# A change to a kernel

A Trainium2 kernel in raw Bass for eight cores. Each change is traced through the code before it is run; then its result is given, and at the end why.

## The inputs

The reference program's inputs, by name, type and shape, before any split over the cores:

~~~text
L0_attn_a_x: float32 [2, 2048, 256]
L0_attn_a_wq: float32 [256, 48]
L0_attn_a_wk: float32 [256, 48]
L0_attn_a_wv: float32 [256, 256]
L0_attn_a_wo: float32 [256, 256]
L0_attn_a_head_dirs: float32 [16, 3]
L0_attn_a_scale: float32 [1]
L0_attn_b_w_qkv: float32 [768, 256]
L0_attn_b_b_qkv: float32 [768]
L0_attn_b_w_out: float32 [256, 256]
L0_attn_b_b_out: float32 [256]
L0_ffn_router_w: float32 [256, 8]
L0_ffn_router_b: float32 [8]
L0_ffn_expert_w: float32 [8, 256, 256]
L0_ffn_expert_b: float32 [8, 256]
~~~

## The kernel

This version passes the check below. Parts that the changes do not touch are left out, as marked.

~~~python
from contextlib import ExitStack
import numpy as np
import concourse.bass as bass
from concourse import mybir
F32 = mybir.dt.float32
BF16 = mybir.dt.bfloat16
ALU = mybir.AluOpType
ACT = mybir.ActivationFunctionType
AX = mybir.AxisListType.X
ds = bass.ds
P = 128
N_CORES = 8
B, T, C, H = 2, 2048, 256, 16
HD = C // H
KC = C // P
NT = T // P
CH = 4
NCH = NT // CH
CW = CH * P
NE = 8
CORES_PER_BATCH = N_CORES // B
OWN = T // CORES_PER_BATCH
OWN_TILES = OWN // P
CHUNK_STEPS = 3
LN_EPS = 1e-5
MASKED = -1e30
BANK = 512
A_TERMS = [(0, 0), (0, 1), (0, 2), (1, 0), (1, 1), (2, 0)]
A_D = 4
A_ROWS = A_D * len(A_TERMS)
A_K = A_ROWS + 3
LAG = 3
RING1, RING2 = 3, 3
TURN_OUT_AT, TURN_MAX_AT = 2, 6
NORMALISE_AT = 14
CLIP = 1.0 - 1e-7
POWER = -3.2
# ... lines 38 to 43 stand in the diff
        self.eng, self.sem, self.base, self.n = eng, sem, base, 0
    def __call__(self, ins):
        self.n += 1
        ins.then_inc(self.sem, 1)
        self.eng.wait_ge(self.sem, self.base + self.n)
def hybrid_kernel(nc, io):
    with ExitStack() as whole:
        def sb(name, shape, dt=F32, ctx=whole):
            return ctx.enter_context(nc.sbuf_tensor(name, shape, dt))
        def ps(name, shape, dt=F32, ctx=whole):
            return ctx.enter_context(nc.psum_tensor(name, shape, dt))
        VO = sb("VO", [P, H, NT, HD])
        STATS = sb("STATS", [P, 2, NT])
        MEAN, RS = STATS[:, 0, :], STATS[:, 1, :]
        identf = sb("identf", [P, P])
        X = sb("X", [P, NT, C])
        own_out = X[:, CH:CH + OWN_TILES, :]
        parts_a = {s: nc.dram_tensor(f"parts_a_{s}", [H, len(A_TERMS), A_D, T], BF16).ap() for s in "qk"}
        parts_b = {s: nc.dram_tensor(f"parts_b_{s}", [H, 3, HD, T], BF16).ap() for s in "qk"}
        def stats_scratch(name, ctx):
            return (sb(name + "_moments", [P, CH, 6], ctx=ctx), sb(name + "_meanvar", [P, CH, 2], ctx=ctx),
                    sb(name + "_wait_word", [P, 1], ctx=ctx))
        def chunk_stats(link, n, scratch):
            moments, meanvar, word = scratch
            nc.vector.memset(word[:], 0.0)
            for t in range(CH):
                last = nc.vector.bn_stats(moments[:, t, :], X[:, ds(n * CH + t, 1), :].rearrange("p a n -> p (a n)"))
            link(last)
            nc.vector.memset(word[:], 0.0)
            for t in range(CH):
                last = nc.vector.bn_aggr(meanvar[:, t, :], moments[:, t, :])
            link(last)
            nc.vector.tensor_scalar(MEAN[:, ds(n * CH, CH)], meanvar[:, :, 0], 1.0, None, ALU.mult)
            link(nc.vector.tensor_scalar(RS[:, ds(n * CH, CH)], meanvar[:, :, 1], LN_EPS, None, ALU.add))
        def normalise_tile(out, tile):
            return nc.vector.tensor_scalar(out, X[:, ds(tile, 1), :].rearrange("p a n -> p (a n)"),
                                           MEAN[:, ds(tile, 1)], RS[:, ds(tile, 1)], ALU.subtract, ALU.mult)
        def rstd_stage(name):
            with ExitStack() as ctx:
                rooted = ctx.enter_context(nc.semaphore(name + "_rooted"))
                with nc.Block() as block:
                    @block.scalar
                    def _(act):
                        nc.scalar.activation(RS[:], RS[:], ACT.Sqrt).then_inc(rooted, 1)
                    @block.vector
                    def _(dve):
                        dve.wait_ge(rooted, 1)
                        nc.vector.reciprocal(RS[:], RS[:])
        def load_stage():
            with ExitStack() as ctx:
                st = stats_scratch("ld", ctx)
                x_in = [ctx.enter_context(nc.semaphore(f"x_in{c}")) for c in range(NCH)]
                consts_in = ctx.enter_context(nc.semaphore("consts_in"))
                steps = ctx.enter_context(nc.semaphore("ld_steps"))
                with nc.Block() as block:
                    @block.sync
                    def _(sp):
                        for c in range(NCH):
                            sp.dma_start(X[:, c * CH:(c + 1) * CH, :],
                                         io["x"][c * CW:(c + 1) * CW].rearrange("(t p) c -> p t c", p=P)).then_inc(x_in[c], 16)
                        sp.dma_start(identf[:], io["ident"]).then_inc(consts_in, 16)
                        sp.wait_ge(consts_in, 16)
                    @block.vector
                    def _(dve):
                        for c in range(NCH):
                            dve.wait_ge(x_in[c], 16)
                            chunk_stats(Linked(dve, steps, c * CHUNK_STEPS), c, st)
        def project_a_stage():
            with ExitStack() as ctx:
                def sem(name):
                    return ctx.enter_context(nc.semaphore("pa_" + name))
                wqk = sb("pa_wqk", [P, KC, 112], ctx=ctx)
                wv = sb("pa_wv", [P, KC, C], ctx=ctx)
                spread = sb("pa_spread", [112, P], ctx=ctx)
                qscale = sb("pa_qscale", [P, 1], ctx=ctx)
                xn = sb("pa_xn", [P, CH, C], ctx=ctx)
                xnT = [sb(f"pa_xnT{i}", [P, KC, CW], ctx=ctx) for i in range(2)]
                qk3 = sb("pa_qk3", [112, CW], ctx=ctx)
# ... lines 122 to 223 left out
        def attention_a_stage():
            units1 = [(i, c, min(c + BANK, (i + 1) * P)) for i in range(NT) for c in range(0, (i + 1) * P, BANK)]
            units2 = [(i, max(i * P, c), c + BANK) for i in range(NT) for c in range(0, T, BANK) if c + BANK > i * P]
            n1, n2 = len(units1), len(units2)
            pt_bufs = 4
            with ExitStack() as ctx:
                def sem(name):
                    return ctx.enter_context(nc.semaphore("aa_" + name))
# ... lines 232 to 236 left out
                vst = [sb(f"aa_vst{i}", [P, NT, 32], ctx=ctx) for i in range(2)]
# ... lines 238 to 240 left out
                pmax = sb("aa_pmax", [P, CH, NT], ctx=ctx)
                negmax = sb("aa_negmax", [P, NT], ctx=ctx)
                mrest = sb("aa_mrest", [P, NT], ctx=ctx)
                mparts = sb("aa_mparts", [P, P], BF16, ctx=ctx)
                zeros = sb("aa_zeros", [P, NT], ctx=ctx)
                word = sb("aa_word", [P, 1], ctx=ctx)
                mrow = sb("aa_mrow", [3 * NT, P], BF16, ctx=ctx)
# ... lines 248 to 274 left out
                with nc.Block() as block:
# ... lines 276 to 310 left out
                    def _(dve):
                        link = Linked(dve, clear_steps)
                        for stack in q1 + k1:
                            nc.vector.memset(stack[:].bitcast(mybir.dt.uint32), 0)
                        for v in vst:
                            link(nc.vector.memset(v[:], 0.0))
                            nc.vector.memset(v[:, :, HD], 1.0)
# ... lines 318 to 323 left out
                        def normalise(head):
                            dve.wait_ge(u_turned, head + 1)
                            nc.vector.reciprocal(rsum[:], u_view[:, :, :, HD]).then_inc(summed, 1)
                            dve.wait_ge(summed, head + 1)
                            nc.vector.tensor_tensor(head_out(head), u_view[:, :, :, 0:HD],
                                                    rsum[:].unsqueeze(3).broadcast_to([P, CH, CH, HD]),
                                                    ALU.mult).then_inc(normalised, 1)
                        def maxima(head, before=None):
# ... lines 332 to 342 left out
                            steps(nc.vector.tensor_scalar(negmax[:], pmax[:, 0, :], -1.0, None, ALU.mult))
# ... lines 344 to 354 left out
                    def _(pool):
# ... lines 356 to 363 left out
                        def copy_values(head, par):
                            src = VO[:, ds(head, 1), :, :].rearrange("p a t d -> p (a t) d")
                            nc.gpsimd.tensor_copy(vst[par][:, :, 0:HD], src).then_inc(v_copied, 1)
                        def split_max(head):
                            pool.wait_ge(max_steps, head * max_links + max_links)
                            pool.wait_ge(m_turned, head)
                            high, mid, low = (mparts[:, i * NT:(i + 1) * NT] for i in range(3))
# ... lines 371 to 379 left out
                        def step(s, par, half):
                            if has_head(s, 1):
                                if not at_first(s):
                                    pool.wait_ge(pv_done, s * NT)
# ... lines 384 to 389 left out
                    def _(act):
                        def copy_acc(head):
                            act.wait_ge(pv_done, head * NT + NT)
                            act.wait_ge(u_turned, head)
                            nc.scalar.activation(u[:], acc[:], ACT.Copy).then_inc(acc_copied, 1)
                        def copy_max_row(head):
                            act.wait_ge(m_turned, head + 1)
                            act.wait_ge(m_in, head * 16)
                            nc.scalar.activation(mrow[:], psM[0:3 * NT, :], ACT.Copy).then_inc(m_row, 1)
                        copy_max_row(0)
                        def step(s, par, half):
                            for n, (i, c0, c1) in enumerate(units2):
# ... lines 402 to 406 left out
                                if not (at_first(s) and i < pt_bufs):
                                    act.wait_ge(pv_done, s * NT + (i + 1 - pt_bufs))
# ... lines 409 to 414 left out
                    def _(pe):
# ... lines 416 to 423 left out
                        def scores1(head, par, n):
                            i, c0, c1 = units1[n]
                            number = head * n1 + n
                            if number >= RING1:
                                pe.wait_ge(taken1, number - RING1 + 1)
                            out = ps1[number % RING1][:, 0:c1 - c0]
                            mask = (out[:, c1 - c0 - P:], 0) if c1 == (i + 1) * P else None
                            masked(out, q1[par][:, i * P:(i + 1) * P], k1[par][:, c0:c1], mask).then_inc(ready1, 1)
                        def scores2(head, par, n):
                            i, c0, c1 = units2[n]
                            number = head * n2 + n
                            if number >= RING2:
                                pe.wait_ge(exped, number - RING2 + 1)
                            out = ps2[number % RING2][:, c0 - (c1 - BANK):]
                            mask = (out[:, 0:P], 1) if c0 == i * P else None
                            masked(out, k2[par][:, i * P:(i + 1) * P], q2[par][:, c0:c1], mask).then_inc(ready2, 1)
                        def product(head, par, i):
# ... lines 441 to 445 left out
                            for j in range(CH):
                                mm = times_values(acc, j, vst[par][:, i, :], pt[i % pt_bufs][:], i, (i == 0, i == NT - CH + j))
# ... lines 448 to 463 left out
                        def step(s, par, half):
# ... lines 465 to 467 left out
                            for m, (i, c0, c1) in enumerate(units2):
                                columns += c1 - c0
                                share = n1 * columns // sum(b - a for _, a, b in units2) if has_head(s, 2) else 0
# ... lines 471 to 491 left out
                            for i in range(NT - LAG, NT):
# ... lines 493 to 496 left out
        def out_project_stage(name, w_name, b_name, load_next, n_chunks):
            with ExitStack() as ctx:
                def sem(n):
                    return ctx.enter_context(nc.semaphore(f"{name}_{n}"))
# ... lines 501 to 511 left out
                with nc.Block() as block:
# ... lines 513 to 557 left out
                    def _(dve):
# ... lines 559 to 564 left out
                        def back(c):
                            link = Linked(dve, stat_steps, c * (CHUNK_STEPS + (1 if b_name else 0)))
                            x_chunk = X[:, c * CH:(c + 1) * CH, :]
                            if b_name:
                                link(nc.vector.tensor_tensor(x_chunk, x_chunk, bias[:].unsqueeze(1).broadcast_to([P, CH, C]), ALU.add))
# ... lines 570 to 572 left out
                            chunk_stats(link, c, st)
# ... lines 574 to 594 left out
        def ffn_stage(name, weights, n_chunks, stats_after):
            ew, eb, rw, rb, countdown, w_in = weights
            HALF = NE // 2
            with ExitStack() as ctx:
                def sem(n):
                    return ctx.enter_context(nc.semaphore(f"{name}_{n}"))
# ... lines 601 to 628 left out
                with nc.Block() as block:
                    @block.scalar
                    def _(act):
# ... lines 632 to 634 left out
                        def chunk(n, par, more):
# ... lines 636 to 639 left out
                            if more:
# ... lines 641 to 645 left out
                    def _(pe):
# ... lines 647 to 663 left out
                        def chunk(n, par, more):
# ... lines 665 to 681 left out
                            for u in range(3, units):
                                if u == 5 and more:
# ... lines 684 to 689 left out
                    def _(dve):
# ... lines 691 to 695 left out
                        def route(n):
                            link = Linked(dve, router_steps, n * router_links)
                            dve.wait_ge(logits_ready, n + 1)
                            link(nc.vector.tensor_tensor(logit[:], psL, over_tokens(rb[:]), ALU.add))
                            link(nc.vector.tensor_reduce(top[:], logit[:], AX, ALU.max))
                            nc.vector.tensor_tensor(logit[:], logit[:], over_experts(top[:]), ALU.subtract).then_inc(shifted, 1)
                            dve.wait_ge(exped, n + 1)
                            link(nc.vector.tensor_reduce(total[:], prob[:], AX, ALU.add))
                            link(nc.vector.reciprocal(total[:], total[:]))
                            link(nc.vector.tensor_tensor(prob[:], prob[:], over_experts(total[:]), ALU.mult))
                            link(nc.vector.tensor_reduce(top[:], prob[:], AX, ALU.max))
                            link(nc.vector.tensor_tensor(hit[:], prob[:], over_experts(top[:]), ALU.is_equal))
                            link(nc.vector.tensor_tensor(hit[:], hit[:], over_tokens(countdown[:]), ALU.mult))
                            link(nc.vector.tensor_reduce(top[:], hit[:], AX, ALU.max))
                            link(nc.vector.tensor_tensor(hit[:], hit[:], over_experts(top[:]), ALU.is_equal))
                            nc.vector.tensor_tensor(gate[:], hit[:], prob[:], ALU.mult).then_inc(gated, 1)
                            dve.wait_ge(gated, n + 1)
                        def chunk(n, more):
                            route(n)
                            link = Linked(dve, x_steps, n * x_links)
                            for u in range(units):
                                t, half = u // 2, u % 2
                                if u == 2:
                                    dve.wait_ge(bias_ready, n + 1)
                                    x_chunk = X[:, ds(n * CH, CH), :]
                                    link(nc.vector.tensor_tensor(x_chunk, psB[:], x_chunk, ALU.add))
                                dve.wait_ge(e_ready, n * units + (u + 1))
                                x_tile = X[:, ds(n * CH + t, 1), :].rearrange("p a n -> p (a n)")
                                for e in range(HALF):
                                    g = half * HALF + e
                                    link(nc.vector.scalar_tensor_tensor(x_tile, psE[u % 2][:, e, :], gate[:, t, g:g + 1],
                                                                        x_tile, ALU.mult, ALU.add))
                                if u == 3 and more:
                                    normalise(n + 1)
                            if stats_after:
                                chunk_stats(link, n, st)
# ... lines 732 to 734 left out
        def project_b_stage():
            with ExitStack() as ctx:
                def sem(name):
                    return ctx.enter_context(nc.semaphore("pb_" + name))
# ... lines 739 to 761 left out
                with nc.Block() as block:
# ... lines 763 to 824 left out
                                        last = nc.tensor.matmul(psV[:, t, :], xnT[:, k, t * P:(t + 1) * P], w[:, k, 2 * C:3 * C],
                                                                start=(k == 0), stop=(k == KC - 1))
                                last.then_inc(v_ready, 1)
                            else:
                                turn_units(back, back % 2)
                        def turn_units(n, par):
                            pe.wait_ge(unit_ready, n + 1)
                            pe.wait_ge(rested, n)
                            for blk in range(HB):
                                for t in range(CH):
                                    last = nc.tensor.transpose(psR[:, blk, t * P:(t + 1) * P], qk[par][:, t, blk * P:(blk + 1) * P], identf[:])
                            last.then_inc(unit_turned, 1)
                        batches(pe, beside)
                    @block.vector
                    def _(dve):
                        dve.wait_ge(w_in, 32)
                        def beside(front, back):
                            if front is not None:
                                n = front
                                dve.wait_ge(turned, n)
                                for t in range(CH):
                                    normalise_tile(xn[:, t, :], n * CH + t).then_inc(normed, 1)
                            if back is not None:
                                m = back
                                unit_vectors(m, qk[back % 2])
                            if front is not None:
                                dve.wait_ge(unit_turned, max(front - 1, 0))
                                for t in range(CH):
                                    dve.wait_ge(qk_ready, n * CH + (t + 1))
                                    nc.vector.tensor_tensor(qk[front % 2][:, t, :], psQK[t % 2][:], bias[:, 0:2 * C], ALU.add).then_inc(qk_taken, 1)
                            if back is not None:
                                dve.wait_ge(high, m + 1)
                                dve.wait_ge(low, m)
                                nc.vector.tensor_tensor(rest[:], psR[:], part[0][:], ALU.subtract).then_inc(rested, 1)
                            if front is not None:
                                dve.wait_ge(v_ready, n + 1)
                                for t in range(CH):
                                    dst = VO[:, :, front * CH + t, :]
                                    nc.vector.tensor_tensor(dst, psV[:, t, :].rearrange("p (h d) -> p h d", h=H),
                                                            bias[:, 2 * C:].rearrange("p (h d) -> p h d", h=H), ALU.add).then_inc(v_taken, 1)
                        def unit_vectors(n, qk):
                            link = Linked(dve, norm_steps, n * 2)
                            dve.wait_ge(squared, n + 1)
                            dve.wait_ge(unit_ready, n)
                            nc.vector.tensor_reduce(norm[:], square[:].rearrange("p t (h d) -> p (t h) d", d=HD), AX, ALU.add).then_inc(summed, 1)
                            dve.wait_ge(rooted, n + 1)
                            link(nc.vector.tensor_scalar(norm[:], norm[:], 1e-12, None, ALU.max))
                            link(nc.vector.reciprocal(norm[:], norm[:]))
                            qk_heads = qk[:].rearrange("p t (h d) -> p (t h) d", d=HD)
                            nc.vector.tensor_tensor(qk_heads, qk_heads, norm[:].unsqueeze(2).broadcast_to([P, CH * 2 * H, HD]),
                                                    ALU.mult).then_inc(unit_ready, 1)
                        batches(dve, beside)
        def attention_b_stage():
            UNIT = 2 * BANK
            per_tile, per_pair = T // UNIT, 2 * T // UNIT
            n_units = NT * per_tile
            q_runs = [(0, 3), (1, 2), (2, 1)]
            k_runs = [3, 2, 1]
            K1 = HD * sum(terms for _, terms in q_runs)
            K2 = K1 + 1
            bank_parts = [(tile, c) for tile in BY_PE for c in range(0, T, BANK)]
            runs = [tiles for p in range(PAIRS) for tiles in [[i for i in (2 * p, 2 * p + 1) if i not in BY_PE]] if tiles]
            run_of = {i: r for r, tiles in enumerate(runs) for i in tiles}
            run_after = {p: [r for r, tiles in enumerate(runs) if tiles[0] // 2 == p] for p in range(PAIRS)}
            n_runs, n_bank_parts = len(runs), len(bank_parts)
            with ExitStack() as ctx:
                def sem(name):
                    return ctx.enter_context(nc.semaphore("ab_" + name))
                f = sb("ab_f", [P, NT, T], ctx=ctx)
                spare = [X[:, NT // 2 + CH * i:NT // 2 + CH * (i + 1), :].rearrange("p t c -> p (t c)").bitcast(BF16) for i in range(2)]
                qs = [sb("ab_qs", [P, T], BF16, ctx=ctx)[:], spare[0]]
                ks = [sb("ab_ks", [P, T], BF16, ctx=ctx)[:], spare[1]]
                neg = sb("ab_neg", [P, NT, T], mybir.dt.uint8, ctx=ctx)
                two = sb("ab_two", [P, P], mybir.dt.uint8, ctx=ctx)
                minus_one = sb("ab_minus_one", [P, P], BF16, ctx=ctx)
                per_right = sb("ab_per_right", [P, P], ctx=ctx)
                vst = sb("ab_vst", [P, NT, 32], ctx=ctx)
# ... lines 902 to 918 stand in the diff
                logged, part_logged = sem("logged"), sem("part_logged")
# ... lines 920 to 928 stand in the diff
                    return f[:, first:last + 1, :].rearrange("p a t -> p (a t)")
                with nc.Block() as block:
                    @block.sync
                    def _(sp):
                        def load(head):
                            row = 0
                            for part, terms in q_runs:
                                src = parts_b["q"][head:head + 1, part].broadcast_to([terms, HD, T])
                                sp.dma_start(qs[head % 2][row:row + terms * HD, :], src).then_inc(stacks_in[head % 2], 16)
                                row += terms * HD
                            row = 0
                            for terms in k_runs:
                                src = parts_b["k"][head:head + 1, 0:terms].rearrange("a e d t -> (a e d) t")
                                sp.dma_start(ks[head % 2][row:row + terms * HD, :], src).then_inc(stacks_in[head % 2], 16)
                                row += terms * HD
                        sp.wait_ge(cleared, 2)
                        load(0)
                        load(1)
                        for h in range(2, H):
                            sp.wait_ge(c_ready, number(h - 1, "cosines", 0))
                            load(h)
                    @block.tensor
                    def _(pe):
                        def unit(head, kind, n):
                            if number(head, kind, n) >= PSC:
                                before = n - PSC if n >= PSC else max(m for m in range(n_units) if m % PSC == n) - n_units
                                pe.wait_ge(c_taken, number(head, kind, before) + 1)
                            out = psC[n % PSC]
                            i, q0 = n // per_tile, n % per_tile * UNIT
                            rows = K1 if kind == "cosines" else K2
                            for c in range(0, UNIT, BANK):
                                last = nc.tensor.matmul(out[:, c:c + BANK], ks[head % 2][0:rows, i * P:(i + 1) * P],
                                                        qs[head % 2][0:rows, q0 + c:q0 + c + BANK], start=True, stop=kind == "cosines")
                            if kind == "numerators":
                                for c in range(0, UNIT, BANK):
                                    last = nc.tensor.matmul(out[:, c:c + BANK], two8, neg8[:, i, q0 + c:q0 + c + BANK],
                                                            start=False, stop=True)
                            last.then_inc(c_ready, 1)
                        def cosines(head, p, some=range(per_pair)):
                            if p == 0:
                                pe.wait_ge(stacks_in[head % 2], (head // 2 + 1) * n_loads)
# ... lines 970 to 976 stand in the diff
                            if k >= n_bank_parts:
                                return
                            i, c = bank_parts[k]
                            pe.wait_ge(arctaned, head * PAIRS + i // 2 + 1)
                            pe.wait_ge(part_logged, head * n_bank_parts + k)
                            nc.tensor.matmul(psX[:], per_right[:], f[:, i, c:c + BANK], start=True, stop=False)
                            nc.tensor.matmul(psX[:], minus_one[:], neg8[:, i, c:c + BANK], start=False,
                                             stop=True).then_inc(part_ready, 1)
                        def products(head, p):
                            if p == 0:
                                pe.wait_ge(acc_copied, head)
                            pe.wait_ge(scaled, head * PAIRS + p + 1)
                            for i in (2 * p, 2 * p + 1):
                                for j in range(OWN_TILES):
                                    last = nc.tensor.matmul(sums[32 * j:32 * j + 32, 0, :], vst[:, i, :], f[:, i, j * P:(j + 1) * P],
                                                            start=(i == 0), stop=(i == NT - 1), skip_group_check=True)
                            last.then_inc(pv_done, 1)
                        for p in range(PAIRS):
# ... lines 995 to 1012 stand in the diff
                    @block.vector
                    def _(dve):
                        nc.vector.memset(vst[:], 0.0).then_inc(cleared, 1)
                        dve.wait_ge(cleared, 1)
                        nc.vector.memset(vst[:, :, HD + 1], 1.0)
                        for stack in ks:
                            nc.vector.memset(stack[K1:K1 + 32, :], -1.0)
                        for stack in qs:
                            nc.vector.memset(stack[K1:K1 + 32, :], 1.0)
                        nc.vector.tensor_scalar(minus_one[:], identf[:], -1.0, None, ALU.mult)
                        nc.vector.tensor_scalar(per_right[:], identf[:], 2.0 / float(np.pi), None, ALU.mult)
                        nc.vector.tensor_scalar(two[:], identf[:], TWO8, None, ALU.mult).then_inc(cleared, 1)
                        def clip_cosines(head, p):
                            if head > 0:
                                dve.wait_ge(pv_done, (head - 1) * PAIRS + p + 1)
                            for n in range(p * per_pair, (p + 1) * per_pair):
                                dve.wait_ge(c_ready, number(head, "cosines", n) + 1)
                                nc.vector.tensor_scalar(place_of(n), psC[n % PSC][:], CLIP, -CLIP, ALU.min, ALU.max).then_inc(c_taken, 1)
# ... lines 1031 to 1037 stand in the diff
                                dve.wait_ge(c_ready, number(head, "numerators", n) + 1)
                                nc.vector.tensor_tensor(place_of(n), psC[n % PSC][:], place_of(n), ALU.mult).then_inc(c_taken, 1)
                        def half_angles(head, run):
                            first, last = runs[run][0], runs[run][-1]
                            dve.wait_ge(arctaned, head * PAIRS + first // 2 + 1)
                            tiles = f[:, first:last + 1, :]
                            nc.vector.scalar_tensor_tensor(tiles, neg[:, first:last + 1, :], float(np.pi) / 2 / ONE8, tiles,
                                                           ALU.mult, ALU.subtract).then_inc(halved, 1)
                        def scale_values(head, p):
# ... lines 1047 to 1054 stand in the diff
                            dve.wait_ge(pv_done, (head + 1) * PAIRS)
                            dve.wait_ge(u_turned, head)
                            nc.vector.tensor_copy(u[:], acc).then_inc(acc_copied, 1)
                        def normalise(head):
                            link = Linked(dve, out_steps, head * out_links)
                            dve.wait_ge(u_turned, head + 1)
                            link(nc.vector.tensor_scalar(least[:], u_view[:, :, HD + 1], 1e-12, None, ALU.mult))
                            link(nc.vector.tensor_tensor(rsum[:], u_view[:, :, HD], least[:], ALU.max))
                            link(nc.vector.reciprocal(rsum[:], rsum[:]))
                            link(nc.vector.tensor_tensor(own_out[:, :, head * HD:(head + 1) * HD], u_view[:, :, 0:HD],
                                                         rsum[:].unsqueeze(2).broadcast_to([P, OWN_TILES, HD]), ALU.mult))
                        for p in range(PAIRS):
                            clip_cosines(0, p)
                            pair_signs(0, p)
                        for h in range(H):
                            more = h + 1 < H
                            for p in range(PAIRS):
                                tangents(h, p)
                                if p == 0 and h > 0:
                                    normalise(h - 1)
                            for run in range(n_runs):
                                half_angles(h, run)
# ... lines 1077 to 1085 stand in the diff
                        normalise(H - 1)
                    @block.gpsimd
# ... lines 1088 to 1094 stand in the diff
                    def _(act):
                        def root_pair(head, p):
                            pair = flat(2 * p, 2 * p + 1)
# ... lines 1098 to 1104 stand in the diff
                        def log_run(head, run):
                            tiles = flat(runs[run][0], runs[run][-1])
                            act.wait_ge(halved, head * n_runs + run + 1)
                            nc.scalar.activation(tiles, tiles, ACT.Ln, bias=1.0, scale=2.0).then_inc(logged, 1)
                        def log_part(head, k):
                            if k >= n_bank_parts:
                                return
                            i, c = bank_parts[k]
                            act.wait_ge(part_ready, head * n_bank_parts + k + 1)
                            nc.scalar.activation(f[:, i, c:c + BANK], psX[:], ACT.Ln, bias=1.0,
                                                 scale=-float(np.pi)).then_inc(part_logged, 1)
                        def power(head, i):
                            if i in BY_PE:
                                act.wait_ge(part_logged, head * n_bank_parts + (BY_PE.index(i) + 1) * T // BANK)
                            else:
                                act.wait_ge(logged, head * n_runs + run_of[i] + 1)
                            nc.scalar.activation(f[:, i, :], f[:, i, :], ACT.Exp, scale=POWER,
                                                 accum_out=ncol[:, i:i + 1]).then_inc(f_ready, 1)
                        for h in range(H):
                            for p in range(PAIRS):
                                root_pair(h, p)
                            for p in range(PAIRS):
                                act.wait_ge(c_taken, number(h, "numerators", (p + 1) * per_pair))
                                nc.scalar.activation(flat(2 * p, 2 * p + 1), flat(2 * p, 2 * p + 1), ACT.Arctan).then_inc(arctaned, 1)
                            nc.scalar.preload_act_table_set("natural_log_exp_and_others")
                            for run in run_after[0]:
                                log_run(h, run)
                            log_part(h, 0)
                            for p in range(PAIRS):
                                power(h, 2 * p)
                                log_part(h, 3 * p + 1)
                                if p == PAIRS - 1:
                                    log_part(h, 3 * p + 2)
                                power(h, 2 * p + 1)
                                if p < PAIRS - 1:
                                    log_part(h, 3 * p + 2)
                                    for run in run_after[p + 1]:
                                        log_run(h, run)
                                    log_part(h, 3 * p + 3)
        def own_first_stage():
            with ExitStack() as ctx:
                kept = sb("of_kept", [P, CH, C], ctx=ctx)
                kept_stats = sb("of_kept_stats", [P, 2, CH], ctx=ctx)
                own = sb("of_own", [P, NCH], mybir.dt.int32, ctx=ctx)
                own_in = ctx.enter_context(nc.semaphore("of_own_in"))
                steps = ctx.enter_context(nc.semaphore("of_steps"))
                with nc.Block() as block:
                    @block.sync
                    def _(sp):
                        sp.dma_start(own[:], io["own"]).then_inc(own_in, 16)
                    @block.vector
                    def _(dve):
                        def chunk(c):
                            return X[:, c * CH:(c + 1) * CH, :].rearrange("p t n -> p (t n)"), STATS[:, :, c * CH:(c + 1) * CH]
                        first, first_stats = chunk(0)
                        link = Linked(dve, steps)
                        nc.vector.tensor_copy(kept_stats[:], first_stats)
                        link(nc.vector.tensor_copy(kept[:].rearrange("p t n -> p (t n)"), first))
                        dve.wait_ge(own_in, 16)
                        for c in range(1, NCH):
                            rows, stats = chunk(c)
                            mine = own[:, c:c + 1]
                            nc.vector.copy_predicated(first_stats, mine.unsqueeze(2).broadcast_to([P, 2, CH]), stats)
                            link(nc.vector.copy_predicated(first, mine.broadcast_to([P, CW * C // P]), rows))
                            nc.vector.copy_predicated(stats, mine.unsqueeze(2).broadcast_to([P, 2, CH]), kept_stats[:])
                            link(nc.vector.copy_predicated(rows, mine.broadcast_to([P, CW * C // P]), kept[:].rearrange("p t n -> p (t n)")))
        def out_project_and_ffn(out_name, w_name, b_name, ln_name, ffn_name, n_chunks, stats_after):
            with ExitStack() as ctx:
                weights, load = ffn_weights(ffn_name, ctx)
                out_project_stage(out_name, w_name, b_name, load, n_chunks)
                rstd_stage(ln_name)
                ffn_stage(ffn_name, weights, n_chunks, stats_after)
        load_stage()
        rstd_stage("ln1")
        project_a_stage()
        attention_a_stage()
        out_project_and_ffn("oa", "wo", None, "ln2", "f1", NCH, True)
# ... lines 1182 to 1222 left out
    for core in range(N_CORES):
# ... lines 1224 to 1241 left out
~~~

## The check

Each version is built for the chip and then run in the instruction-level simulator with its race detector on. The run must end, and the outputs must be finite and agree with the reference within bounds. A version can fail by a data race, a semaphore race, a deadlock, NaN or inf, wrong values, a read of memory that it has not written, or a refusal by the build. The simulator fills memory that was never written with NaN and refuses most reads of bytes that still belong to an earlier tile. The race detector takes semaphore waits and drains, with what follows from them, as order. Queue order serves between TensorE's matmuls and transposes, except in the row-tile case below; on another engine it does not order a compute instruction's write after an earlier compute instruction's read, whatever the distance. It also counts as data races, when nothing orders them, two engines on one PSUM bank and 32-partition quadrant, reads included; two matmuls from different row tiles of one tiling mode into one bank and quadrant; and two Pool instructions in which different Q7 cores both read or both write the same 16 partitions, the cores being counted from each operand's start partition. A wait on an engine's compute instruction covers its earlier compute instructions. Most reads of SBUF or PSUM bytes last written under another tensor's name are refused, padding included.

## Change 1, to the kernel above

~~~diff
--- before.py
+++ after.py
@@ -38,6 +38,7 @@
 PAIRS = NT // 2
 BY_PE = (5, 7, 9, 11, 13, 15)
 PSC = 3
+POOL_SIGNS = (2, 3, 4, 5, 6)
 ONE8, TWO8 = 0x38, 0x40
 class Linked:
     def __init__(self, eng, sem, base=0):
@@ -902,17 +903,18 @@
                 u = sb("ab_u", [P, P], ctx=ctx)
                 least = sb("ab_least", [P, OWN_TILES], ctx=ctx)
                 rsum = sb("ab_rsum", [P, OWN_TILES], ctx=ctx)
+                ncol = sb("ab_ncol", [P, NT], ctx=ctx)
                 psC = [ps(f"ab_psC{i}", [P, UNIT], ctx=ctx) for i in range(PSC)]
                 psX = ps("ab_psX", [P, BANK], ctx=ctx)
                 sums = ps("ab_sums", [P, 4, P], ctx=ctx)
                 acc, psT = sums[:, 0, :], sums[:, 1, :]
-                ncol, rcol = sums[:, 2, 0:NT], sums[:, 3, 0:NT]
+                rcol = sums[:, 2, 0:NT]
                 u_view = psT.rearrange("p (j e) -> p j e", j=OWN_TILES)
                 two8 = two[:].bitcast(mybir.dt.float8e4)
                 neg8 = neg[:].bitcast(mybir.dt.float8e4)
                 cleared, stacks_in = sem("cleared"), [sem("stacks_in0"), sem("stacks_in1")]
                 c_ready, c_taken = sem("c_ready"), sem("c_taken")
-                neg_ready = sem("neg_ready")
+                dve_neg_ready, pool_neg_ready = sem("dve_neg_ready"), sem("pool_neg_ready")
                 squared, first_squared = sem("squared"), sem("first_squared")
                 rooted, arctaned = sem("rooted"), sem("arctaned")
                 halved, part_ready = sem("halved"), sem("part_ready")
@@ -920,9 +922,15 @@
                 f_ready = sem("f_ready")
                 scale_steps, scaled, pv_done = sem("scale_steps"), sem("scaled"), sem("pv_done")
                 acc_copied, u_turned, out_steps = sem("acc_copied"), sem("u_turned"), sem("out_steps")
-                n_loads, out_links, scale_links = 16 * (len(q_runs) + len(k_runs)), 4, 2
+                n_loads, out_links, scale_links = 16 * (len(q_runs) + len(k_runs)), 4, 1
                 def number(head, kind, n):
                     return (2 * head + (kind == "numerators")) * n_units + n
+                def pool_signed(head, p):
+                    return 2 * ((head - 1) * len(POOL_SIGNS) + sum(o <= p for o in POOL_SIGNS))
+                def dve_signed(head, p):
+                    if head == 0:
+                        return 2 * (p + 1)
+                    return 2 * (PAIRS + (head - 1) * (PAIRS - len(POOL_SIGNS)) + sum(o not in POOL_SIGNS for o in range(p + 1)))
                 def place_of(n):
                     return f[:, n // per_tile, n % per_tile * UNIT:(n % per_tile + 1) * UNIT]
                 def flat(first, last):
@@ -970,7 +978,10 @@
                             for m in some:
                                 unit(head, "cosines", p * per_pair + m)
                         def numerators(head, p):
-                            pe.wait_ge(neg_ready, head * NT + 2 * p + 2)
+                            if head > 0 and p in POOL_SIGNS:
+                                pe.wait_ge(pool_neg_ready, pool_signed(head, p))
+                            else:
+                                pe.wait_ge(dve_neg_ready, dve_signed(head, p))
                             for m in range(per_pair):
                                 unit(head, "numerators", p * per_pair + m)
                         def minus_half_angle(head, k):
@@ -995,18 +1006,24 @@
                             cosines(0, p)
                         for h in range(H):
                             more = h + 1 < H
+                            def next_cosines(p, some):
+                                if more and p < PAIRS:
+                                    cosines(h + 1, p, some)
                             for p in range(PAIRS):
                                 numerators(h, p)
                             minus_half_angle(h, 0)
+                            minus_half_angle(h, 1)
+                            next_cosines(0, [0])
+                            minus_half_angle(h, 2)
+                            next_cosines(0, [1, 2])
                             for p in range(PAIRS):
-                                minus_half_angle(h, 3 * p + 1)
-                                if more:
-                                    cosines(h + 1, p, range(PSC))
-                                minus_half_angle(h, 3 * p + 2)
+                                minus_half_angle(h, 3 * p + 3)
                                 products(h, p)
-                                minus_half_angle(h, 3 * p + 3)
-                                if more:
-                                    cosines(h + 1, p, range(PSC, per_pair))
+                                minus_half_angle(h, 3 * p + 4)
+                                next_cosines(p, [3])
+                                next_cosines(p + 1, [0])
+                                minus_half_angle(h, 3 * p + 5)
+                                next_cosines(p + 1, [1, 2])
                             pe.wait_ge(acc_copied, h + 1)
                             pe.wait_ge(out_steps, h * out_links)
                             nc.tensor.transpose(psT, u[:], identf[:]).then_inc(u_turned, 1)
@@ -1031,7 +1048,7 @@
                         def pair_signs(head, p):
                             dve.wait_ge(c_taken, number(head, "cosines", (p + 1) * per_pair))
                             nc.vector.tensor_scalar(neg[:, 2 * p:2 * p + 2, :], f[:, 2 * p:2 * p + 2, :], 0.0, ONE8,
-                                                    ALU.is_lt, ALU.mult).then_inc(neg_ready, 2)
+                                                    ALU.is_lt, ALU.mult).then_inc(dve_neg_ready, 2)
                         def tangents(head, p):
                             dve.wait_ge(rooted, head * PAIRS + p + 1)
                             for n in range(p * per_pair, (p + 1) * per_pair):
@@ -1047,8 +1064,8 @@
                             tiles = slice(2 * p, 2 * p + 2)
                             link = Linked(dve, scale_steps, (head * PAIRS + p) * scale_links)
                             dve.wait_ge(f_ready, head * NT + 2 * p + 2)
+                            nc.vector.reciprocal(vst[:, tiles, HD], ncol[:, tiles])
                             link(nc.vector.reciprocal(rcol[:, tiles], ncol[:, tiles]))
-                            link(nc.vector.tensor_copy(vst[:, tiles, HD], rcol[:, tiles]))
                             nc.vector.tensor_tensor(vst[:, tiles, 0:HD], VO[:, head, tiles, :],
                                                     rcol[:, tiles].unsqueeze(2).broadcast_to([P, 2, HD]), ALU.mult).then_inc(scaled, 1)
                         def copy_sums(head):
@@ -1077,9 +1094,9 @@
                             for p in range(PAIRS):
                                 scale_values(h, p)
                                 if more:
-                                    if p > 0:
-                                        pair_signs(h + 1, p - 1)
                                     clip_cosines(h + 1, p)
+                                    if p not in POOL_SIGNS and p < PAIRS - 1:
+                                        pair_signs(h + 1, p)
                             copy_sums(h)
                             if more:
                                 pair_signs(h + 1, PAIRS - 1)
@@ -1088,7 +1105,12 @@
                     def _(pool):
                         for h in range(1, H):
                             for p in range(PAIRS):
-                                pool.wait_ge(neg_ready, h * NT + 2 * p + 2)
+                                if p in POOL_SIGNS:
+                                    pool.wait_ge(c_taken, number(h, "cosines", (p + 1) * per_pair))
+                                    nc.gpsimd.tensor_scalar(neg[:, 2 * p:2 * p + 2, :], f[:, 2 * p:2 * p + 2, :], 0.0, ONE8,
+                                                            ALU.is_lt, ALU.mult).then_inc(pool_neg_ready, 2)
+                                else:
+                                    pool.wait_ge(dve_neg_ready, dve_signed(h, p))
                                 nc.gpsimd.tensor_tensor(flat(2 * p, 2 * p + 1), flat(2 * p, 2 * p + 1), flat(2 * p, 2 * p + 1),
                                                         ALU.mult).then_inc(squared, 2)
                     @block.scalar
@@ -1098,7 +1120,7 @@
                             if head > 0:
                                 act.wait_ge(squared, (head - 1) * NT + 2 * p + 2)
                             else:
-                                act.wait_ge(neg_ready, 2 * p + 2)
+                                act.wait_ge(dve_neg_ready, dve_signed(0, p))
                                 nc.scalar.activation(pair, pair, ACT.Square).then_inc(first_squared, 1)
                                 act.wait_ge(first_squared, p + 1)
                             nc.scalar.activation(pair, pair, ACT.Abs_reciprocal_sqrt, bias=1.0, scale=-1.0).then_inc(rooted, 1)
~~~

### Trace

1. The hunks in order.
 - Constants: adds `POOL_SIGNS = (2, 3, 4, 5, 6)`.
 - Buffers: `ncol` moves from the PSUM tile `sums` to a new SBUF tensor of [P, 16] F32, 64 bytes per partition. `rcol` becomes `sums[:, 2, 0:NT]`. `neg_ready` splits into `dve_neg_ready` and `pool_neg_ready`.
 - `scale_links` goes from 2 to 1; `pool_signed` and `dve_signed` are added.
 - PE `numerators` picks one of the two semaphores. The PE head loop issues half-angle parts earlier and splits the cosine units differently.
 - DVE `pair_signs` increments `dve_neg_ready`; `scale_values` writes `vst[..., HD]` by a second reciprocal; the DVE loop signs only pairs 0, 1 and 7 for later heads.
 - Pool signs pairs 2 to 6 of heads 1 to 15, then squares `f`.
 - ACT `root_pair` waits on `dve_signed(0, p)` for head 0.

2. Do the semaphore counts match? Head 0: DVE signs p = 0..7, giving 2..16, and `dve_signed(0, p)` is 2(p+1). Head 1: DVE order is p = 0, 1, then 7 after `copy_sums`, giving 18, 20, 22; the formula gives 2(8+0+1) = 18, 20, and 2(8+3) = 22. Head 15, p = 7: 2(8 + 14·3 + 3) = 106, the total of 16 + 15·6. Pool at head 1, p = 2 gives 2, and p = 6 gives 10; head 15, p = 6 gives 2(70+5) = 150 = 15·10. Each semaphore has one incrementing engine, so the counts agree.

3. Does moving `ncol` leave it unguarded? ACT writes it by `accum_out=ncol[:, i:i + 1]` and increments `f_ready`; DVE waits `f_ready` at `head * NT + 2 * p + 2` before both reciprocals. The next head's `power` overwrites column i. For a non-PE tile it follows `halved` of head h+1, a later DVE instruction than every `scale_values(h, p)`. For a PE tile it follows `part_ready`, then `arctaned`, then head h+1's tangents on DVE, again later. Both writers are ordered, and the bytes are written before their first read.

4. Does the bank of `sums` now collide? PE writes `acc` there in `products`, DVE writes and reads `rcol`. `scale_values(h, p+1)` waits for `f_ready` of tile 2p+3. On ACT, `power(2p+3)` follows `log_part(3p+4)`, which waits for `part_ready` of part 3p+4; PE issues that part after `products(h, p)`. The Trainium skill says matmuls complete in program order. For p = 6 the part is 22, below 24, so the link exists on the last trip too. DVE thus enters the bank only after the previous products, and the next ones wait for `scaled`. The new `minus_half_angle(h, 3p+3)` before `products` would have let ACT's `power(2p+2)` overlap PE in the bank, but its accumulator is now in SBUF. The transpose waits for `acc_copied`, and `normalise` waits for `u_turned`. No conflict here.

5. Does the new PE order lock up? Parts 0, 1, 2 come before the loop: part 1 waits for log 0, part 2 for log 1, which ACT reaches after `power(0)`; neither needs products. At p = 0, part 3 waits for log 2, after `power(1)`. `products(0)` waits for `scaled`, which needs only `f_ready` of 2. Cosine unit 3 reuses slot 0 and waits for the clip of unit 0, which DVE runs after `pv_done` of pair 0. Units 4, 5, 6 wait for clips of units 1, 2, 3, all of pair 0. A middle trip, p = 3: unit 15 waits for 12, units 16 to 18 for 13 to 15, all of pair 3, whose products are already issued. At p = 7 unit 31 waits for unit 28; `p < PAIRS` stops the rest, and parts 24 and above return at once. No cycle appears.

6. Are the `scale_values` neighbours sound? `nc.vector.reciprocal(vst[:, tiles, HD], ncol[:, tiles])` and the next reciprocal only share a read. The link on the second precedes the multiply that reads `rcol`. `scaled` on the multiply covers the earlier DVE write of column HD. For the next head, overwriting `vst` follows `copy_sums`, which waited for all products. One increment per call matches `scale_links` = 1.

7. Is the Pool's write of `neg` safe against old readers? It waits for `c_taken` of `cosines` pair p of head h. That clip waited for `pv_done` of head h-1, pair p. Old readers are the numerators and half-angle parts on PE, earlier in its order (tile 5's parts 0 to 3 precede `products(2)`, tile 13's parts 16 to 19 precede `products(6)`), and `half_angles` on DVE, earlier than the clip. The new readers wait for `pool_neg_ready`. Ordered.

8. Is the Pool operand legal? Source F32 SBUF, output uint8 SBUF, both 128 partitions, no PSUM. The Trainium skill gives no refusal for it; the same operation on DVE made the same values.

9. Now the two neighbouring Pool instructions for p in 2..6. First: `nc.gpsimd.tensor_scalar(neg[:, 2 * p:2 * p + 2, :], f[:, 2 * p:2 * p + 2, :], ...)` reads tiles 2p and 2p+1 of `f`. Next: `nc.gpsimd.tensor_tensor(flat(2 * p, 2 * p + 1), ...)` writes those same tiles in place. Question: what orders the write after the read? Formerly the reader was DVE and Pool waited on `neg_ready` in both cases. Now `pool.wait_ge(dve_neg_ready, ...)` stands only in the `else` arm; the `if` arm waits only on `c_taken` before the read. The increment of `pool_neg_ready` is waited for by PE alone. The square does not wait on anything that PE does afterwards either: it issues straight behind.

10. Does queue order close that? By the check's own terms, off TensorE a queue does not order a write after an earlier read, whatever the distance. The Trainium skill's page on GPSIMD says completion gates only what waits on the instruction's semaphore and does not hold back the next Pool instruction. Each core does handle its own 16 partitions, so real values may well come out right, yet the pair of accesses is unordered to the detector. First trip: h = 1, p = 2, tiles 4 and 5 of `f`, all 128 partitions. It recurs for 5 pairs of 15 heads.

11. Remaining place: ACT's `root_pair` for later heads waits for `squared`, which Pool still raises by 2 per pair. `neg` is read by PE after the Pool signal, and by DVE after `arctaned`, which follows the numerators. Nothing else is left open.

12. Weighing: counts, banks, liveness and the moved `ncol` hold. The one fault is the missing wait on Pool between the sign read of `f` and the in-place square, present on every schedule from head 1, pair 2. The forecast is a data race report; values would probably agree otherwise.

Verdict before the run: it fails with a data race (chance of passing: 7 in 100).

### Result

The version passed the check. It also gave the right result on a Trainium2 chip.

## Why change 1 passed

A near version failed with a data race:

~~~text
PsumBankConflict: PSUM bank conflict (core 0): Activation WRITE(ab_sums) and the earlier DVE WRITE(ab_sums) both use PSUM bank 7, partitions 0-31, and nothing orders them: the earlier instruction is DVE instruction #1316 and engine Activation is only synchronized with DVE instructions through #1309.
Prior Instruction I-17749 : DVE Reciprocal wait:S[ab_f_ready]>=2 out=[dt.float32@ab_sums_set+384:[[512, 128], [1, 2]]] in=[dt.float32@ab_sums_set+256:[[512, 128], [1, 2]]]  update:S[ab_scale_steps]++1
[cut]
~~~

From that version to this one:

~~~diff
--- before.py
+++ after.py
@@ -904,9 +904,10 @@
                 least = sb("ab_least", [P, OWN_TILES], ctx=ctx)
                 rsum = sb("ab_rsum", [P, OWN_TILES], ctx=ctx)
+                ncol = sb("ab_ncol", [P, NT], ctx=ctx)
                 psC = [ps(f"ab_psC{i}", [P, UNIT], ctx=ctx) for i in range(PSC)]
                 psX = ps("ab_psX", [P, BANK], ctx=ctx)
                 sums = ps("ab_sums", [P, 4, P], ctx=ctx)
                 acc, psT = sums[:, 0, :], sums[:, 1, :]
-                ncol, rcol = sums[:, 2, 0:NT], sums[:, 3, 0:NT]
+                rcol = sums[:, 2, 0:NT]
                 u_view = psT.rearrange("p (j e) -> p j e", j=OWN_TILES)
                 two8 = two[:].bitcast(mybir.dt.float8e4)
@@ -922,5 +923,5 @@
                 scale_steps, scaled, pv_done = sem("scale_steps"), sem("scaled"), sem("pv_done")
                 acc_copied, u_turned, out_steps = sem("acc_copied"), sem("u_turned"), sem("out_steps")
-                n_loads, out_links, scale_links = 16 * (len(q_runs) + len(k_runs)), 4, 2
+                n_loads, out_links, scale_links = 16 * (len(q_runs) + len(k_runs)), 4, 1
                 def number(head, kind, n):
                     return (2 * head + (kind == "numerators")) * n_units + n
@@ -1064,6 +1065,6 @@
                             link = Linked(dve, scale_steps, (head * PAIRS + p) * scale_links)
                             dve.wait_ge(f_ready, head * NT + 2 * p + 2)
+                            nc.vector.reciprocal(vst[:, tiles, HD], ncol[:, tiles])
                             link(nc.vector.reciprocal(rcol[:, tiles], ncol[:, tiles]))
-                            link(nc.vector.tensor_copy(vst[:, tiles, HD], rcol[:, tiles]))
                             nc.vector.tensor_tensor(vst[:, tiles, 0:HD], VO[:, head, tiles, :],
                                                     rcol[:, tiles].unsqueeze(2).broadcast_to([P, 2, HD]), ALU.mult).then_inc(scaled, 1)
~~~

The change could most easily have broken in PSUM bank 7, which holds `sums`. On PE, `minus_half_angle(h, 3 * p + 3)` now stands before `products(h, p)`, so ACT's `power(h, 2 * p + 2)` no longer waits, through `part_ready`, for products that had waited for `scaled`. That old order protected the bank in the passing kernel.

In the near version `ncol` and `rcol` were both in `sums`. The message names DVE's `Reciprocal` with `wait:S[ab_f_ready]>=2` (head 0, pair 0), writing offset 384, which is `rcol`, against an unordered Activation write. That write is likely `power(0, 2)` through `accum_out`; the Activation instruction is not printed in full.

`ncol = sb("ab_ncol", [P, NT], ctx=ctx)` takes ACT out of the bank. PE and DVE, which remain, stay ordered: `f_ready` for pair p+1 needs `power(2p+3)`, which follows part 3p+4, issued after `products(h, p)`.

The deciding rule is the PSUM page's and the message's: two engines on one bank and quadrant need an order even at different addresses.

On Pool, the sign read and the in-place square cover the same 128 partitions from the same start. The GPSIMD page has each core start the next instruction only after its own share, so on the chip each core's read likely precedes its write.

The trace in hindsight. The forecast drawn from step 10 went wrong; what step 9 states is true, since no wait stands between the two Pool instructions. Step 10 says "the pair of accesses is unordered to the detector". It applied the check's sentence about a write after an earlier read to Pool, and took it that a report must follow. The run reported no race for this Pool pair; no message says why.

The printed lines showed the shape of the pair. Both instructions use tiles 2p and 2p+1 of `f` on all partitions from start 0, so core k reads and later writes only its own 16 partitions. Step 10 itself noted that each core handles its own partitions, then set this aside. The GPSIMD page's warning concerns partitions that a different core wrote in the preceding instruction, which is not this case. The run of the passing version reported no other fault either.

Step 12's "The one fault is the missing wait on Pool", its "on every schedule" and its forecast of a data race fall with it. Step 4 found the true risk and closed it correctly, though it named PE as the engine that ACT would meet in the bank, where the message names DVE. The counts in steps 2, 5 and 7 recount as stated.

To carry over. When PE work is reordered, check which accumulators in a shared PSUM bank depended on the old order. For a Pool write after a Pool read of the same bytes, take a wait or an explicit drain as the order, not the queue.
